# A change to a kernel

A Trainium2 kernel in raw Bass for eight cores. Each change is traced through the code before it is run; then its result is given, and at the end why.

## The inputs

From the reference program:

~~~python
kernel_name = 'mk_seq_postln_d1_jaxref_1024_9d717e'
def setup_inputs(seed: int = 0):
    np.random.seed(seed)
    _w = jnp.asarray
    def _L0_attn_setup():
        import jax, jax.numpy as jnp
        import numpy as np
        import math
        NUM_RFS = 1024
        DIM = 1024
        OUT_DIM = 1024
        B, S = (4, 2048)
        def _rfs(xw, ab, AB, gs):
            dot_products = jnp.einsum('...d,rd->...r', xw, ab[:, None] * gs)
            correction = (0.5 * jnp.sum(xw * xw, axis=-1))[..., None] * (ab * ab)
            return 1.0 / math.sqrt(NUM_RFS) * AB * jnp.exp(dot_products - correction)
        key = jax.random.key(seed)
        k1, k2, k3, k4 = jax.random.split(key, 4)
        x = jax.random.normal(k1, (B, S, DIM), dtype=jnp.float32) * 0.03
        input_weights = jax.random.normal(k2, (OUT_DIM, DIM), dtype=jnp.float32) * 0.03
        xis = jax.random.uniform(k3, (NUM_RFS,), dtype=jnp.float32) * 0.5
        proj_matrix = jax.random.normal(k4, (NUM_RFS, DIM), dtype=jnp.float32)
        return {'x': x, 'input_weights': input_weights, 'xis': xis, 'proj_matrix': proj_matrix}
    _L0_attn_in = _L0_attn_setup()
    def _L0_ffn_setup():
        import jax, jax.numpy as jnp
        import numpy as np
        DIM = 1024
        HIDDEN = 3072
        SCALE = 1.0 / 127.0
        def _dequant(w_int, dtype):
            return w_int.astype(dtype) * jnp.asarray(SCALE, dtype)
        key = jax.random.key(seed)
        k_x, k_g, k_u, k_d = jax.random.split(key, 4)
        x = jax.random.normal(k_x, (4, 2048, DIM), dtype=jnp.float32)
        w_gate = jax.random.randint(k_g, (HIDDEN, DIM), -127, 128, dtype=jnp.int32)
        w_up = jax.random.randint(k_u, (HIDDEN, DIM), -127, 128, dtype=jnp.int32)
        w_down = jax.random.randint(k_d, (DIM, HIDDEN), -127, 128, dtype=jnp.int32)
        return {'x': x, 'w_gate': w_gate, 'w_up': w_up, 'w_down': w_down}
    _L0_ffn_in = _L0_ffn_setup()
    _d = {
        "L0_attn_x": _L0_attn_in["x"],
        "L0_attn_input_weights": _L0_attn_in["input_weights"],
        "L0_attn_xis": _L0_attn_in["xis"],
        "L0_attn_proj_matrix": _L0_attn_in["proj_matrix"],
        "L0_ffn_w_gate": _L0_ffn_in["w_gate"],
        "L0_ffn_w_up": _L0_ffn_in["w_up"],
        "L0_ffn_w_down": _L0_ffn_in["w_down"],
    }
    _x0 = _d["L0_attn_x"]
    _d["L0_attn_x"] = jax.random.normal(jax.random.fold_in(jax.random.key(seed), 1), (2, 8192, 1024), dtype=_x0.dtype)
    del _x0
    return _d
~~~

## The kernel

This version passes the check below.

~~~python
import math
import numpy as np
import ml_dtypes
import concourse.bass as bass
import concourse.mybir as mybir
from concourse.bass_utils import run_bass_kernel_spmd
F32 = mybir.dt.float32
BF16 = mybir.dt.bfloat16
I8 = mybir.dt.int8
AF = mybir.ActivationFunctionType
OP = mybir.AluOpType
NCORES = 8
D = 1024
H = 3072
T = 2048
TILE = 512
NT = T // TILE
NM = T // 128
DK = D // 128
RC = D // 128
HC = H // 128
HP = HC // 2
LN32 = math.log(32.0)
KB = 1024
SLOT = 7 * 1024
A_BLOCK = {1: 4, 2: 5, 3: 0, 4: 1, 5: 6, 6: 3, 7: 2}
B_BLOCK = {1: 4, 2: 0, 3: 2, 4: 3, 5: 1, 6: 6, 7: 5}
SBUF0 = 16512
ENGINES = ("sync", "gpsimd", "vector", "scalar", "tensor")
class Prog:
    def __init__(self, nc):
        self.nc = nc
        self.q = {e: [] for e in ENGINES}
        self.sem = {}
        self.count = {}
        self.waited = {}
    def counter(self, name):
        if name not in self.sem:
            self.sem[name] = self.nc.alloc_semaphore(name)
            self.count[name] = 0
        return self.sem[name]
    def wait(self, eng, *tokens):
        for tok in tokens:
            if tok is None:
                continue
            name, val = tok
            if self.waited.get((eng, name), 0) >= val:
                continue
            self.waited[eng, name] = val
            self.q[eng].append(lambda e, h=self.sem[name], v=val: e.wait_ge(h, v))
    def run(self, eng, fn, *tokens):
        self.wait(eng, *tokens)
        self.q[eng].append(fn)
    def mark(self, eng, fn, *tokens, by=1, name=None):
        self.wait(eng, *tokens)
        name = name or "s_" + eng
        h = self.counter(name)
        self.count[name] += by
        self.q[eng].append(lambda e: fn(e).then_inc(h, by))
        return name, self.count[name]
    def dma(self, eng, name, dst, src, *tokens):
        return self.mark(eng, lambda e: e.dma_start(dst, src), *tokens, by=16, name=name)
def build_nc():
    nc = bass.Bass("TRN2", target_bir_lowering=False)
    xfm_h = nc.dram_tensor("xfm", [128, NT * 4096], F32, kind="ExternalInput")
    xtok_h = nc.dram_tensor("xtok", [T, D], F32, kind="ExternalInput")
    projT_h = nc.dram_tensor("projT", [128, 8192], F32, kind="ExternalInput")
    iwT_h = nc.dram_tensor("iwT", [128, 8192], F32, kind="ExternalInput")
    wgu_h = nc.dram_tensor("wgu", [128, HC * 2048], I8, kind="ExternalInput")
    wd_h = nc.dram_tensor("wd", [128, HC * 1024], I8, kind="ExternalInput")
    t_hbm = nc.dram_tensor("t_hbm", [128, 7, 6144], BF16, kind="Internal")
    x1_hbm = nc.dram_tensor("x1_hbm", [T, D], BF16, kind="Internal")
    xisc_h = nc.dram_tensor("xisc", [128, DK], F32, kind="ExternalInput")
    out_h = nc.dram_tensor("out", [T, D], F32, kind="ExternalOutput")
    p = Prog(nc)
    def at(name, kb, cols, dt):
        return nc.alloc_sbuf_tensor_at(name, [128, cols], dt, offset=SBUF0 + int(kb * KB))
    ident = at("ident", 0, 128, BF16)
    identsrc = at("identsrc", 0.25, 128, BF16)
    mhalf = at("mhalf", 0.5, 128, BF16)
    xisc = at("xisc_sb", 1, DK, F32)
    biasx = at("biasx", 1.0625, DK, F32)
    lnst = at("lnst", 1.125, 8 * 8, F32)
    lnst2 = at("lnst2", 1.375, 8 * 16, F32)
    proj = at("proj", 2, 8192, BF16)
    iw = at("iw", 18, 8192, BF16)
    xf = at("xf", 34, NT * 4096, BF16)
    wt = at("wt", 66, 8192, BF16)
    fe = at("fe", 82, NT * 4096, BF16)
    xtok = at("xtok_sb", 114, 4 * 1024, F32)
    sqw = at("sqw", 114, 8192, BF16)
    z1 = at("z1", 130, 3 * 1024, F32)
    sqx = at("sqx", 130, 2 * 4096, BF16)
    swbc = at("swbc", 146, 1024, F32)
    sbc = at("sbc", 150, 2 * 512, F32)
    arg = at("arg", 182, 2 * 1024, F32)
    junk = at("junk", 196, 1024, BF16)
    x1k = at("x1k", 58, 4 * 1024, BF16)
    x1t = at("x1t", 2, NT * 4096, BF16)
    xsum = at("xsum", 34, 2 * 3 * 2048, BF16)
    hact = at("hact", 58, HC * 2048, BF16)
    ring = at("ring", 154, 2 * SLOT, BF16)
    ebuf = at("ebuf", 182, 4 * 512, F32)
    wbuf = at("wbuf", 190, 4 * 512, F32)
    stage5 = at("stage5", 198, 7 * 512, BF16)
    zd = at("zd", 2, 8 * 1024, F32)
    tbuf = [at(f"tbuf{i}", kb, 6144, BF16) for i, kb in enumerate((154, 34, 178))]
    sbuf = [at(f"sbuf{i}", kb, 6144, BF16) for i, kb in enumerate((46, 166))]
    xres = at("xres", 190, 8 * 1024, BF16)
    junk2 = at("junk2", 206, 512, BF16)
    P = nc.alloc_psum_tensor("P", [128, 8 * 512], F32)
    def bank(b, n=1):
        return P[:, b * 512:(b + n) * 512]
    freed = {b: None for b in range(8)}
    t_xis = p.dma("sync", "ld_xis", xisc[:, :], xisc_h[:, :])
    t_src = p.mark("vector", lambda e: e.memset(identsrc[:, :], 1.0))
    t_half = p.mark("vector", lambda e: e.memset(mhalf[:, :], -0.5))
    t_bias = p.mark("vector", lambda e: e.tensor_scalar_add(biasx[:, :], xisc[:, :], -LN32), t_xis)
    def load(name, dst, src, *tokens):
        return p.dma("gpsimd", name, dst, src, *tokens)
    ld_x, ld_pj, ld_iw = {}, {}, {}
    def load_x(t, k):
        o = t * 4096 + k * 1024
        ld_x[t, k] = load(f"ld_x{t}{k}", xf[:, o:o + 1024], xfm_h[:, o:o + 1024])
    def load_pj(g, k):
        o = g * 4096 + k * 1024
        ld_pj[g, k] = load(f"ld_pj{g}{k}", proj[:, o:o + 1024], projT_h[:, o:o + 1024])
    for k in range(4):
        load_x(0, k)
        load_pj(0, k)
    t_ident = p.mark("gpsimd", lambda e: e.affine_select(
        ident[:, :], identsrc[:, :], [[-1, 128]], OP.is_equal, 0.0, base=0, channel_multiplier=1), t_src)
    for k in range(4):
        load_pj(1, k)
    def sums(view, toks, plan):
        out = {0: toks, 1: toks}
        for o, eng in zip((6, 4, 5, 3, 2), plan):
            one_sum(out, o, view, toks, eng)
        return out
    def one_sum(out, o, view, toks, eng):
        i, j, op = {6: (0, 2, OP.add), 4: (0, 1, OP.add), 5: (3, 1, OP.add),
                    3: (3, 0, OP.subtract), 2: (2, 1, OP.subtract)}[o]
        behind = {3: out.get(5), 2: out.get(6)}.get(o, ())
        out[o] = (p.mark(eng, lambda e: e.tensor_tensor(view(o), view(i), view(j), op), *toks, *behind),)
    def slot_block(s, i, lo=0, hi=1024):
        return ring[:, s * SLOT + i * 1024 + lo:s * SLOT + i * 1024 + hi]
    ld_stage, st_stage, stage_done = {}, {}, {}
    def stage_block(s, i, n=1):
        if s < 6:
            o = (s % 4) * 3584 + i * 512
            return ring[:, o:o + n * 512]
        return stage5[:, i * 512:(i + n) * 512]
    def stage_load(s):
        b = s % 4 if s < 6 else 4
        free = st_stage.get(s - 4 if s < 6 else s - 1 if s > 6 else None)
        ld_stage[s] = load(f"ld_stage{b}", stage_block(s, 0, 4), wd_h[:, s * 2048:(s + 1) * 2048], free)
    def stage_sums(s):
        done = sums(lambda i: stage_block(s, i), (ld_stage[s],), ["gpsimd"] * 5)
        stage_done[s] = [done[o][0] for o in (6, 4, 5, 3, 2)]
    def stage_store(s):
        b = s % 4 if s < 6 else 4
        st_stage[s] = p.dma("sync", f"st_stage{b}", t_hbm[:, :, s * 512:(s + 1) * 512],
                            stage_block(s, 0, 7).rearrange("p (k n) -> p k n", k=7), *stage_done[s])
    for t in (1, 2, 3):
        for k in range(4):
            load_x(t, k)
    for k in range(4):
        ld_iw[k] = load(f"ld_iw{k}", iw[:, k * 2048:(k + 1) * 2048], iwT_h[:, k * 2048:(k + 1) * 2048])
    for s in range(4):
        stage_load(s)
    ORDER = list(range(1, HP)) + [0]
    ld_ring, w_sum = {}, {}
    def load_ring(n, *tokens):
        s = n % 2
        ld_ring[n] = load(f"ld_ring{s}", ring[:, s * SLOT:s * SLOT + 4096],
                          wgu_h[:, ORDER[n] * 4096:(ORDER[n] + 1) * 4096], *tokens)
    def ring_sums(n, w):
        w_sum[n, w] = sums(lambda i: slot_block(n % 2, i, w * 512, w * 512 + 512), (ld_ring[n],), ["gpsimd"] * 5)
    ld_xt = {}
    z1_read = {}
    def load_xt(i):
        s = i % 4
        first = (ld_iw[3], sw_mm[0]) if i < 4 else ()
        ld_xt[i] = p.dma("sync", f"ld_xt{s}", xtok[:, s * 1024:(s + 1) * 1024],
                         xtok_h[i * 128:(i + 1) * 128, :], *first, z1_read.get(i - 4))
    s_ready, sbc_used = {}, {}
    sq_read = {}
    t_sq = {}
    def norm_x(t):
        o = (t % 2) * 4096
        for k in range(2):
            a, b = k * 2048, (k + 1) * 2048
            t_sq[t, k] = p.mark("vector", lambda e, a=a, b=b: e.tensor_tensor(
                sqx[:, o + a:o + b], xf[:, t * 4096 + a:t * 4096 + b], xf[:, t * 4096 + a:t * 4096 + b], OP.mult),
                ld_x[t, 2 * k], ld_x[t, 2 * k + 1], sq_read.get(t - 2))
    def norm_x_mm(t, b):
        o = (t % 2) * 4096
        for dk in range(DK):
            fn = lambda e, dk=dk: e.matmul(
                bank(b), mhalf[:, :], sqx[:, o + dk * 512:o + (dk + 1) * 512], start=(dk == 0), stop=(dk == DK - 1))
            if dk < DK - 1:
                p.run("tensor", fn, t_sq[t, dk // 4], t_half, freed[b])
            else:
                sq_read[t] = p.mark("tensor", fn)
        c = (t % 2) * 512
        s_ready[t] = p.mark("scalar", lambda e: e.activation(
            sbc[:, c:c + 512], bank(b), AF.Copy), sq_read[t], sbc_used.get(t - 2))
        freed[b] = s_ready[t]
    def norm_w(k):
        a, b = k * 2048, (k + 1) * 2048
        t_sq["w", k] = p.mark("vector", lambda e: e.tensor_tensor(
            sqw[:, a:b], iw[:, a:b], iw[:, a:b], OP.mult), ld_iw[k])
    unit = [0]
    arg_used = {}
    arg_n = [0]
    t_exp = {}
    def evict_exp(ps, sb, t_s, rc, width, out, t_mm):
        s = arg_n[0] % 2
        arg_n[0] += 1
        a = arg[:, s * 1024:s * 1024 + width]
        t_arg = p.mark("vector", lambda e: e.scalar_tensor_tensor(
            a, sb, xisc[:, rc:rc + 1], ps, OP.mult, OP.add), t_mm, t_s, t_xis, arg_used.get(s))
        t_out = p.mark("scalar", lambda e: e.activation(
            out, a, AF.Exp, bias=biasx[:, rc:rc + 1], scale=xisc[:, rc:rc + 1]), t_arg, t_bias)
        arg_used[s] = t_out
        return t_arg, t_out
    def feat_mm(rc, dk, t, b, g):
        lhsT = proj[:, g * 4096 + dk * 512 + (rc % 4) * 128:g * 4096 + dk * 512 + (rc % 4) * 128 + 128]
        rhs = xf[:, t * 4096 + dk * 512:t * 4096 + (dk + 1) * 512]
        fn = lambda e: e.matmul(bank(b), lhsT, rhs, start=(dk == 0), stop=(dk == DK - 1))
        w = (ld_x[t, dk // 2], ld_pj[g, dk // 2], freed[b] if dk == 0 else None)
        if dk == DK - 1:
            return p.mark("tensor", fn, *w)
        p.run("tensor", fn, *w)
        return None
    def feat_unit(t, g, mid=None):
        b0 = 4 * (unit[0] % 2)
        unit[0] += 1
        toks = {}
        for dk in range(DK):
            if dk == 6 and mid is not None:
                mid((b0 + 7) % 8)
            for j in range(4):
                toks[j] = feat_mm(4 * g + j, dk, t, b0 + j, g)
        return b0, toks
    def feat_evict(t, g, b0, toks):
        for j in range(4):
            rc = 4 * g + j
            o = (t % 2) * 512
            freed[b0 + j], t_exp[t, rc] = evict_exp(
                bank(b0 + j), sbc[:, o:o + 512], s_ready[t], rc, 512,
                fe[:, t * 4096 + rc * 512:t * 4096 + (rc + 1) * 512], toks[j])
            sbc_used[t] = freed[b0 + j]
    t_wexp = {}
    def w_mm(rc, dk, oh, b):
        lhsT = proj[:, (rc // 4) * 4096 + dk * 512 + (rc % 4) * 128:(rc // 4) * 4096 + dk * 512 + (rc % 4) * 128 + 128]
        rhs = iw[:, dk * 1024 + oh * 512:dk * 1024 + (oh + 1) * 512]
        fn = lambda e: e.matmul(bank(b), lhsT, rhs, start=(dk == 0), stop=(dk == DK - 1))
        w = (ld_iw[dk // 2], freed[b] if dk == 0 else None)
        if dk == DK - 1:
            return p.mark("tensor", fn, *w)
        p.run("tensor", fn, *w)
        return None
    def w_unit(n, mid=None):
        b0 = 4 * (unit[0] % 2)
        unit[0] += 1
        toks = {}
        for dk in range(DK):
            for j in range(2):
                for oh in range(2):
                    toks[j] = w_mm(2 * n + j, dk, oh, b0 + 2 * j + oh)
        if mid is not None:
            mid((b0 + 4) % 8 + 2)
        return b0, toks
    sw_ready = [None]
    def w_evict(n, b0, toks):
        for j in range(2):
            rc = 2 * n + j
            t_arg, t_wexp[rc] = evict_exp(bank(b0 + 2 * j, 2), swbc[:, :], sw_ready[0], rc, 1024,
                                          wt[:, rc * 1024:(rc + 1) * 1024], toks[j])
            freed[b0 + 2 * j] = freed[b0 + 2 * j + 1] = t_arg
    sw_mm = [None]
    def norm_w_mm(b):
        for dk in range(DK):
            for h in range(2):
                fn = lambda e, dk=dk, h=h: e.matmul(
                    bank(b + h), mhalf[:, :], sqw[:, dk * 1024 + h * 512:dk * 1024 + (h + 1) * 512],
                    start=(dk == 0), stop=(dk == DK - 1))
                if dk < DK - 1 or h == 0:
                    p.run("tensor", fn, t_sq["w", dk // 2], freed[b + h])
                else:
                    sw_mm[0] = p.mark("tensor", fn)
        sw_ready[0] = p.mark("scalar", lambda e: e.activation(swbc[:, :], bank(b, 2), AF.Copy), sw_mm[0])
        freed[b] = freed[b + 1] = sw_ready[0]
    norm_x(0)
    u = feat_unit(0, 0)
    norm_x_mm(0, 7)
    feat_evict(0, 0, *u)
    norm_x(1)
    u = feat_unit(0, 1)
    feat_evict(0, 1, *u)
    u = feat_unit(1, 0, mid=lambda b: norm_x_mm(1, b))
    norm_x(2)
    feat_evict(1, 0, *u)
    u = feat_unit(1, 1)
    norm_x(3)
    feat_evict(1, 1, *u)
    u = feat_unit(2, 0, mid=lambda b: norm_x_mm(2, b))
    feat_evict(2, 0, *u)
    norm_w(0)
    norm_w(1)
    u = feat_unit(2, 1)
    feat_evict(2, 1, *u)
    norm_w(2)
    norm_w(3)
    u = feat_unit(3, 0, mid=lambda b: norm_x_mm(3, b))
    feat_evict(3, 0, *u)
    for n in range(4):
        u = w_unit(n, mid=norm_w_mm if n == 0 else None)
        if n == 0:
            for i in range(4):
                load_xt(i)
        w_evict(n, *u)
    for s in range(6):
        stage_sums(s)
        stage_store(s)
        if s < 2:
            stage_load(s + 4)
    for n in (1, 0):
        load_ring(n, *[st_stage[s] for s in ((2, 3) if n == 1 else (4, 5))])
        for w in range(2):
            ring_sums(n, w)
    u = feat_unit(3, 1)
    feat_evict(3, 1, *u)
    t_mm1 = ("s_tensor", p.count["s_tensor"])
    ln_done = {}
    def ln_stats(n, z, t_z):
        c = 8 * (n % 8)
        col = lambda j: lnst[:, c + j:c + j + 1]
        t_m = p.mark("vector", lambda e: e.tensor_scalar_mul(col(1), col(0), -1.0 / D), t_z)
        t_m2 = p.mark("vector", lambda e: e.scalar_tensor_tensor(
            col(2), col(1), -1.0, col(1), OP.mult, OP.mult), t_m)
        t_v = p.mark("vector", lambda e: e.tensor_scalar_add(col(3), col(2), 1e-5), t_m2)
        t_s = p.mark("scalar", lambda e: e.activation(junk[:, :], z, AF.Square, accum_out=col(4)), t_z)
        t_l = p.mark("scalar", lambda e: e.activation(
            col(5), col(4), AF.Ln, bias=col(3), scale=1.0 / D), t_v, t_s)
        t_r = p.mark("scalar", lambda e: e.activation(col(6), col(5), AF.Exp, scale=-0.5), t_l)
        return col(1), col(6), t_r
    def attn_mm(i, oh, rc, b):
        t, m = divmod(i, 4)
        lhsT = fe[:, t * 4096 + rc * 512 + m * 128:t * 4096 + rc * 512 + (m + 1) * 128]
        rhs = wt[:, rc * 1024 + oh * 512:rc * 1024 + (oh + 1) * 512]
        fn = lambda e: e.matmul(bank(b), lhsT, rhs, start=(rc == 0), stop=(rc == RC - 1))
        w = (t_exp[t, rc], t_wexp[rc], freed[b] if rc == 0 else None)
        if rc == RC - 1 and oh == 1:
            return p.mark("tensor", fn, *w)
        p.run("tensor", fn, *w)
        return None
    ln1 = {}
    def attn(i, between=None):
        b0 = 2 * ((i + 2) % 3)
        for rc in range(RC):
            for oh in range(2):
                tok = attn_mm(i, oh, rc, b0 + oh)
        s = i % 3
        z = z1[:, s * 1024:(s + 1) * 1024]
        xt = xtok[:, (i % 4) * 1024:(i % 4 + 1) * 1024]
        c = 8 * (i % 8)
        t_z = p.mark("vector", lambda e: e.scalar_tensor_tensor(
            z, bank(b0, 2), 1.0, xt, OP.mult, OP.add, accum_out=lnst[:, c:c + 1]),
            tok, ld_xt[i], ln1.get(i - 3))
        freed[b0] = freed[b0 + 1] = t_z
        z1_read[i] = t_z
        if i + 4 < NM:
            load_xt(i + 4)
        negm, rstd, t_r = ln_stats(i, z, t_z)
        if between is not None:
            between()
        o = (i % 4) * 1024
        ln1[i] = p.mark("vector", lambda e: e.tensor_scalar(
            x1k[:, o:o + 1024], z, negm, rstd, OP.add, OP.mult), t_r, t_mm1, turned.get(i - 4), st_x1.get(i - 4))
        st_x1[i] = p.dma("sync", f"st_x1{i % 4}", x1_hbm[i * 128:(i + 1) * 128, :], x1k[:, o:o + 1024], ln1[i])
    t_x1t, turned, st_x1 = {}, {}, {}
    def turn(i, b):
        t, m = divmod(i, 4)
        pt = bank(b).bitcast(BF16)
        for dk in range(DK):
            fn = lambda e, dk=dk: e.transpose(
                pt[:, dk * 128:(dk + 1) * 128], x1k[:, (i % 4) * 1024 + dk * 128:(i % 4) * 1024 + (dk + 1) * 128], ident[:, :])
            if dk == DK - 1:
                tok = p.mark("tensor", fn)
            else:
                p.run("tensor", fn, ln1[i], t_ident, freed[b] if dk == 0 else None)
        turned[i] = tok
        dst = x1t[:, t * 4096:(t + 1) * 4096].rearrange("p (dk n) -> p dk n", dk=DK)[:, :, m * 128:(m + 1) * 128]
        src = pt.rearrange("p (dk n) -> p dk n", dk=DK)
        t_x1t[i] = freed[b] = p.mark("scalar", lambda e: e.activation(dst, src, AF.Copy), tok, t_mm1)
    x_op = {}
    def x_block(pr, i):
        if i < 4:
            row, col = ((0, 0), (1, 1), (0, 1), (1, 0))[i]
            o = (2 * pr + col) * 4096 + row * 2048
            return x1t[:, o:o + 2048]
        o = (pr * 3 + i - 4) * 2048
        return xsum[:, o:o + 2048]
    def x_sum(pr, o):
        toks = tuple(t_x1t[i] for i in range(8 * pr, 8 * pr + 8)) + (t_mm1,)
        out = x_op.setdefault(pr, {0: toks, 1: toks})
        one_sum(out, o, lambda i: x_block(pr, i), toks, "vector")
    x_todo = [5, 3, 4, 6, 2]
    def x_sum_next():
        x_sum(0, x_todo.pop(0))
    for i in range(NM):
        attn(i, x_sum_next if 10 <= i < 15 else None)
        if i >= 2:
            turn(i - 2, 6 + i % 2)
    t_h = {}
    eb_free, wb_free = {}, {}
    unit_pe = {}
    def hslot(s, half, tile):
        o = s * 4096 + half * 2048 + tile * 512
        return hact[:, o:o + 512]
    def product(k, n, pr, w, b, start, stop, *tokens):
        i, j = A_BLOCK[k], B_BLOCK[k]
        for dk in range(4):
            lhsT = slot_block(n % 2, i, w * 512 + dk * 128, w * 512 + (dk + 1) * 128)
            rhs = x_block(pr, j)[:, dk * 512:(dk + 1) * 512]
            fn = lambda e, dk=dk, lhsT=lhsT, rhs=rhs: e.matmul(
                bank(b), lhsT, rhs, start=(start and dk == 0), stop=(stop and dk == 3),
                skip_group_check=not start)
            if dk == 3:
                return p.mark("tensor", fn)
            p.run("tensor", fn, *w_sum[n, w][i], *x_op[pr][j], *tokens)
    def gate_up(u, n, pr, w):
        s = ORDER[n]
        bB, bC, bA, bZ = range(4 * w, 4 * w + 4)
        sc = 1.0 if w == 0 else 1.0 / 16129.0
        par = w * 2 + u % 2
        eb = ebuf[:, par * 512:(par + 1) * 512]
        wb = wbuf[:, par * 512:(par + 1) * 512]
        t4 = product(4, n, pr, w, bB, True, True, freed[bB])
        c4 = p.mark("scalar", lambda e: e.activation(eb, bank(bB), AF.Copy, scale=sc), t4, eb_free.get(par))
        t5 = product(5, n, pr, w, bC, True, True, freed[bC])
        e1 = p.mark("vector", lambda e: e.scalar_tensor_tensor(eb, bank(bC), -sc, eb, OP.mult, OP.add), t5, c4)
        t1 = product(1, n, pr, w, bA, True, True, freed[bA])
        e2 = p.mark("vector", lambda e: e.scalar_tensor_tensor(eb, bank(bA), sc, eb, OP.mult, OP.add), t1, e1)
        t6 = product(6, n, pr, w, bZ, True, True, freed[bZ])
        w1 = p.mark("vector", lambda e: e.scalar_tensor_tensor(
            wb, bank(bZ), sc, eb, OP.mult, OP.add), t6, e2, wb_free.get(par))
        freed[bZ] = w1
        t2 = product(2, n, pr, w, bB, False, True, c4)
        t3 = product(3, n, pr, w, bC, False, True, e1)
        t7 = product(7, n, pr, w, bA, True, True, e2)
        unit_pe[u] = t7
        h = {(i, j): hslot(s, i, 2 * pr + j) for i in range(2) for j in range(2)}
        late = (ln1[NM - 1],) + (tuple(st_x1[i] for i in range(NM - 4, NM)) + (turned[NM - 1],) if s == 0 else ())
        if w == 0:
            def silu(i, j, src, *tokens):
                return p.mark("scalar", lambda e: e.activation(h[i, j], src, AF.Silu, scale=1.0 / 127.0), *tokens)
            g21 = silu(1, 0, bank(bB), t2, *late)
            w2 = p.mark("vector", lambda e: e.scalar_tensor_tensor(wb, bank(bC), sc, wb, OP.mult, OP.add), t3, w1)
            g12 = silu(0, 1, bank(bC), t3, w2)
            w3 = p.mark("vector", lambda e: e.scalar_tensor_tensor(
                wb, bank(bB), -sc, wb, OP.mult, OP.add), t2, g21, w2)
            e3 = p.mark("vector", lambda e: e.scalar_tensor_tensor(eb, bank(bA), sc, eb, OP.mult, OP.add), t7, w1)
            wb_free[par] = silu(1, 1, wb, w3)
            eb_free[par] = silu(0, 0, eb, e3)
            freed[bB], freed[bC], freed[bA] = w3, g12, e3
            t_h[u] = eb_free[par]
            return
        sg = t_h[u]
        def mult(i, j, b, *tokens):
            return p.mark("vector", lambda e: e.scalar_tensor_tensor(
                h[i, j], bank(b), sc, h[i, j], OP.mult, OP.mult), sg, *tokens)
        h21 = mult(1, 0, bB, t2)
        w2 = p.mark("vector", lambda e: e.scalar_tensor_tensor(wb, bank(bC), sc, wb, OP.mult, OP.add), t3, w1)
        w3 = p.mark("vector", lambda e: e.scalar_tensor_tensor(wb, bank(bB), -sc, wb, OP.mult, OP.add), t2, w2)
        h12 = mult(0, 1, bC, t3)
        e3 = p.mark("vector", lambda e: e.scalar_tensor_tensor(eb, bank(bA), sc, eb, OP.mult, OP.add), t7, w1)
        wb_free[par] = p.mark("gpsimd", lambda e: e.tensor_tensor(h[1, 1], wb, h[1, 1], OP.mult), w3, sg)
        eb_free[par] = p.mark("gpsimd", lambda e: e.tensor_tensor(h[0, 0], eb, h[0, 0], OP.mult), e3, sg)
        freed[bB], freed[bC], freed[bA] = w3, h12, e3
        t_h[u] = (e3, eb_free[par])
    units = [(0, 0), (1, 0), (0, 1), (1, 1)] + [(n, pr) for n in range(2, HP) for pr in range(2)]
    for u, (n, pr) in enumerate(units):
        gate_up(u, n, pr, 0)
        if u == 0:
            turn(NM - 2, 6)
        if u == 1:
            x_sum(1, 3)
            x_sum(1, 4)
        gate_up(u, n, pr, 1)
        if u == 0:
            turn(NM - 1, 3)
            x_sum(1, 5)
        if u == 1:
            x_sum(1, 6)
            x_sum(1, 2)
        if pr == 1:
            s = {0: 6, 1: 7, 3: 8, 5: 9, 7: 10, 9: 11}.get(n)
            if n + 2 < HP:
                load_ring(n + 2, unit_pe[u])
            if s is not None:
                stage_load(s)
            if n + 2 < HP:
                for w in range(2):
                    ring_sums(n + 2, w)
            if s is not None:
                stage_sums(s)
                stage_store(s)
    SEQ = (4, 5, 1, 3, 7, 2, 6)
    last = len(units) - 1
    ld_t, t_pe = {}, {}
    def load_t(i):
        b = i % 3
        first = {0: (unit_pe[last - 2],), 1: (unit_pe[last - 1],),
                 2: (unit_pe[last], *t_h[last])}.get(i, ())
        ld_t[i] = p.dma("sync" if i < 3 else "scalar", f"ld_t{b}", tbuf[b][:, :], t_hbm[:, B_BLOCK[SEQ[i % 7]], :],
                        *first, t_pe.get(i - 3), *st_stage.values())
    ld_xr = {}
    xr_done = {}
    def xr(row, m):
        o = ((1 - row) * 4096 if row else 0) + m * 1024
        o = row * 4096 + m * 1024
        return xres[:, o:o + 1024]
    def load_xr(pr, row, m):
        i = 8 * pr + 4 * row + m
        behind = (st_stage[11],) if row else (unit_pe[last], *t_h[last])
        ld_xr[pr, row, m] = p.dma("sync", f"ld_xr{row}{m}", xr(row, m), x1_hbm[i * 128:(i + 1) * 128, :],
                                  st_x1[i], *(behind if pr == 0 else (xr_done[0, m],)))
    for m in range(4):
        load_xr(0, 1, m)
    load_t(0)
    load_t(1)
    for m in range(4):
        load_xr(0, 0, m)
    load_t(2)
    s_op = {}
    s_used = {}
    def h_block(pr, i):
        row, col = ((0, 0), (1, 1), (0, 1), (1, 0))[i]
        return hact[:, :].rearrange("p (s h t n) -> p s h t n", s=HP, h=2, t=4)[:, :, col, 2 * pr + row, :]
    def s_sum(pr, o):
        i, j, op = {6: (0, 2, OP.add), 4: (0, 1, OP.add), 5: (3, 1, OP.add),
                    3: (3, 0, OP.subtract), 2: (2, 1, OP.subtract)}[o]
        if o < 4:
            dst = h_block(pr, o)
            behind = s_op[pr, {3: 5, 2: 6}[o]]
        else:
            b = o % 2 if o != 4 else 1
            b = {6: 0, 4: 1, 5: 0}[o]
            dst = sbuf[b][:, :].rearrange("p (s n) -> p s n", s=HP)
            behind = s_used.get(b) or unit_pe[last]
        a, c = h_block(pr, i), h_block(pr, j)
        s_op[pr, o] = p.mark("vector", lambda e: e.tensor_tensor(dst, a, c, op), behind, *h_done[pr])
    h_done = {0: t_h[last - 1], 1: t_h[last]}
    def s_view(pr, o):
        if o < 4:
            return h_block(pr, o)
        return sbuf[{6: 0, 4: 1, 5: 0}[o]][:, :].rearrange("p (s n) -> p s n", s=HP)
    def zq(row, col, m):
        o = m * 2048 + row * 1024 + col * 512
        return zd[:, o:o + 512]
    st_out = {}
    part = {}
    def lcol(row, m, j):
        c = 16 * (4 * row + m) + j
        return lnst2[:, c:c + 1]
    junk_used = [None]
    def square_half(row, col, m, tok):
        junk_used[0] = p.mark("scalar", lambda e: e.activation(
            junk2[:, :], zq(row, col, m), AF.Square, accum_out=lcol(row, m, 2 + col)), tok, junk_used[0])
        return junk_used[0]
    def norm_out(pr, row, m, t_a, t_early, early, late):
        col = lambda j: lcol(row, m, j)
        t_e = p.mark("vector", lambda e: e.tensor_scalar(
            col(4), col(2 + early), 1.0 / D, 1e-5, OP.mult, OP.add), t_early)
        t_q = square_half(row, late, m, t_a)
        t_m = p.mark("vector", lambda e: e.tensor_scalar(col(5), col(0), col(1), 1.0 / D, OP.add, OP.mult), t_a)
        t_n = p.mark("vector", lambda e: e.tensor_scalar(col(6), col(0), col(1), -1.0 / D, OP.add, OP.mult), t_a)
        t_v = p.mark("vector", lambda e: e.scalar_tensor_tensor(
            col(7), col(6), col(5), col(4), OP.mult, OP.add), t_n, t_e)
        t_l = p.mark("scalar", lambda e: e.activation(
            col(8), col(2 + late), AF.Ln, bias=col(7), scale=1.0 / D), t_v, t_q)
        t_r = p.mark("scalar", lambda e: e.activation(col(9), col(8), AF.Exp, scale=-0.5), t_l)
        z = zd[:, m * 2048 + row * 1024:m * 2048 + (row + 1) * 1024]
        t_o = p.mark("vector", lambda e: e.tensor_scalar(z, z, col(6), col(9), OP.add, OP.mult), t_r)
        i = 8 * pr + 4 * row + m
        st_out[pr, row, m] = p.dma("sync", f"st{row}{m}", out_h[i * 128:(i + 1) * 128, :], z, t_o)
    def add(out, b, sc, other, acc, *tokens):
        if acc is None:
            return p.mark("vector", lambda e: e.scalar_tensor_tensor(
                out, bank(b), sc, other, OP.mult, OP.add), *tokens)
        return p.mark("vector", lambda e: e.scalar_tensor_tensor(
            out, bank(b), sc, other, OP.mult, OP.add, accum_out=acc), *tokens)
    def pool(out, a, c, op, *tokens):
        return p.mark("gpsimd", lambda e: e.tensor_tensor(out, a, c, op), *tokens)
    zt = {}
    def down_evict(pr, k, m, b, tok):
        z11, z12, z21, z22 = zq(0, 0, m), zq(0, 1, m), zq(1, 0, m), zq(1, 1, m)
        x0, x1 = xr(0, m), xr(1, m)
        if k == 4:
            zt[m] = {21: add(z21, b, 1.0, x1[:, 0:512], None, tok, ld_xr[pr, 1, m], st_out.get((pr - 1, 1, m)))}
            freed[b] = zt[m][21]
            return
        q = zt[m]
        if k == 5:
            q[12] = add(z12, b, 1.0, x0[:, 512:1024], None, tok, ld_xr[pr, 0, m], st_out.get((pr - 1, 0, m)))
            q[11] = add(z11, b, -1.0, z21, None, q[21])
            freed[b] = q[11]
        elif k == 1:
            q[11] = freed[b] = add(z11, b, 1.0, z11, None, tok, q[11])
        elif k == 3:
            q[12] = freed[b] = add(z12, b, 1.0, z12, lcol(0, m, 1), tok, q[12])
            q["q12"] = square_half(0, 1, m, q[12])
            q[22] = pool(z22, z11, z12, OP.add, q[11], q[12])
            t = pool(z11, z11, x0[:, 0:512], OP.add, q[22])
            q[11] = pool(z11, z11, x1[:, 0:512], OP.subtract, t)
            t = pool(z22, z22, x0[:, 512:1024], OP.subtract, q[22])
            q[22] = xr_done[pr, m] = pool(z22, z22, x1[:, 512:1024], OP.add, t)
        elif k == 7:
            q[11] = freed[b] = add(z11, b, 1.0, z11, lcol(0, m, 0), tok, q[11])
            norm_out(pr, 0, m, q[11], q["q12"], 1, 0)
        elif k == 2:
            q[21] = freed[b] = add(z21, b, 1.0, z21, lcol(1, m, 0), tok, q[21])
            q["q21"] = square_half(1, 0, m, q[21])
            q[22] = pool(z22, z22, z21, OP.subtract, q[22], q[21])
        else:
            q[22] = freed[b] = add(z22, b, 1.0, z22, lcol(1, m, 1), tok, q[22])
            norm_out(pr, 1, m, q[22], q["q21"], 0, 1)
    def down(i):
        pr, k = i // 7, SEQ[i % 7]
        o = A_BLOCK[k]
        ready = s_op[pr, o] if o > 1 else None
        view = s_view(pr, o)
        t_b = tbuf[i % 3]
        for m in range(4):
            b = (4 * i + m) % 8
            for s in range(HP):
                lhsT = view[:, s, m * 128:(m + 1) * 128]
                rhs = t_b[:, s * 512:(s + 1) * 512]
                fn = lambda e, lhsT=lhsT, rhs=rhs, s=s, b=b: e.matmul(
                    bank(b), lhsT, rhs, start=(s == 0), stop=(s == HP - 1))
                if s == HP - 1:
                    tok = p.mark("tensor", fn)
                elif s == 0:
                    p.run("tensor", fn, ld_t[i], ready, *h_done[pr], freed[b])
                else:
                    p.run("tensor", fn)
            down_evict(pr, k, m, b, tok)
        t_pe[i] = tok
        if o in (6, 4, 5):
            s_used[{6: 0, 4: 1, 5: 0}[o]] = tok
        if i + 3 < 14:
            load_t(i + 3)
    s_sum(0, 6)
    for i in range(14):
        pr, k = i // 7, SEQ[i % 7]
        down(i)
        if k == 4:
            s_sum(pr, 4)
        elif k == 5:
            s_sum(pr, 2)
        elif k == 1:
            s_sum(pr, 5)
        elif k == 3:
            s_sum(pr, 3)
        elif k == 2 and pr == 0:
            s_sum(1, 6)
            for m in range(4):
                load_xr(1, 1, m)
                load_xr(1, 0, m)
    p.wait("sync", *st_out.values())
    with nc.Block() as block:
        @block.sync
        def _(e):
            for f in p.q["sync"]:
                f(e)
        @block.gpsimd
        def _(e):
            for f in p.q["gpsimd"]:
                f(e)
        @block.vector
        def _(e):
            for f in p.q["vector"]:
                f(e)
        @block.scalar
        def _(e):
            for f in p.q["scalar"]:
                f(e)
        @block.tensor
        def _(e):
            for f in p.q["tensor"]:
                f(e)
    return nc
_NC_CACHE = None
def _get_nc():
    global _NC_CACHE
    if _NC_CACHE is None:
        _NC_CACHE = build_nc()
    return _NC_CACHE
def kernel(L0_attn_x, L0_attn_input_weights, L0_attn_xis, L0_attn_proj_matrix,
           L0_ffn_w_gate, L0_ffn_w_up, L0_ffn_w_down):
    x = np.asarray(L0_attn_x, dtype=np.float32)
    iw = np.asarray(L0_attn_input_weights, dtype=np.float32)
    xis = np.asarray(L0_attn_xis, dtype=np.float32)
    proj = np.asarray(L0_attn_proj_matrix, dtype=np.float32)
    wg = np.asarray(L0_ffn_w_gate, dtype=np.int32)
    wu = np.asarray(L0_ffn_w_up, dtype=np.int32)
    wd = np.asarray(L0_ffn_w_down, dtype=np.int32)
    def pack(mT, nchunk):
        f = mT.shape[1]
        return np.ascontiguousarray(
            mT.reshape(nchunk, 128, f).transpose(1, 0, 2).reshape(128, nchunk * f))
    xr = x.reshape(16384, D)
    xfmT = xr.T
    projT = np.ascontiguousarray(
        proj.T.reshape(DK, 128, 2, 512).transpose(1, 2, 0, 3).reshape(128, 8192))
    iwT = pack(np.ascontiguousarray(iw.T), DK)
    quads = ((0, 0), (1, 1), (0, 1), (1, 0))
    gu = np.stack([wg.astype(np.int8), wu.astype(np.int8)]).reshape(2, 2, HP, 128, 2, 4, 128)
    gu = np.stack([gu[:, i, :, :, j] for i, j in quads])
    wgu = np.ascontiguousarray(gu.transpose(5, 2, 0, 1, 4, 3).reshape(128, HC * 2048))
    wdq = wd.T.astype(np.int8).reshape(2, HP, 128, 2, 512)
    wdq = np.stack([wdq[i, :, :, j] for i, j in quads])
    wdT = np.ascontiguousarray(wdq.transpose(2, 1, 0, 3).reshape(128, HC * 1024))
    xisc = np.ascontiguousarray(xis.reshape(DK, 128).T)
    in_maps = []
    for c in range(NCORES):
        xfc = xfmT[:, c * T:(c + 1) * T].reshape(DK, 128, NT, TILE)
        xfc = np.ascontiguousarray(
            xfc.transpose(1, 2, 0, 3).reshape(128, NT * 4096))
        in_maps.append(dict(
            xfm=xfc, xtok=np.ascontiguousarray(xr[c * T:(c + 1) * T]),
            projT=projT, iwT=iwT, wgu=wgu, wd=wdT, xisc=xisc))
    nc = _get_nc()
    res = run_bass_kernel_spmd(nc, in_maps, core_ids=list(range(NCORES)))
    out = np.concatenate([res.results[c]["out"] for c in range(NCORES)], axis=0)
    return out.reshape(2, 8192, D)
~~~

## The check

Each version is built for the chip and then run in the instruction-level simulator with its race detector on. The run must end, and the outputs must be finite and agree with the reference within bounds. A version can fail by a data race, a semaphore race, a deadlock, NaN or inf, wrong values, a read of memory that it has not written, or a refusal by the build. The simulator fills memory that was never written with NaN and refuses most reads of bytes that still belong to an earlier tile.

## Change 1, to the kernel above

~~~diff
--- before.py
+++ after.py
@@ -94,15 +94,16 @@
     swbc = at("swbc", 146, 1024, F32)
     sbc = at("sbc", 150, 2 * 512, F32)
     arg = at("arg", 182, 2 * 1024, F32)
-    junk = at("junk", 196, 1024, BF16)
+    junk = at("junk", 205, 1024, BF16)
     x1k = at("x1k", 58, 4 * 1024, BF16)
     x1t = at("x1t", 2, NT * 4096, BF16)
     xsum = at("xsum", 34, 2 * 3 * 2048, BF16)
     hact = at("hact", 58, HC * 2048, BF16)
+    zh = at("zh", 58, HC * 1024, F32)
     ring = at("ring", 154, 2 * SLOT, BF16)
     ebuf = at("ebuf", 182, 4 * 512, F32)
     wbuf = at("wbuf", 190, 4 * 512, F32)
-    stage5 = at("stage5", 198, 7 * 512, BF16)
+    stage = [at(f"stage{i}", kb, 7 * 512, BF16) for i, kb in enumerate((198, 190))]
     zd = at("zd", 2, 8 * 1024, F32)
     tbuf = [at(f"tbuf{i}", kb, 6144, BF16) for i, kb in enumerate((154, 34, 178))]
     sbuf = [at(f"sbuf{i}", kb, 6144, BF16) for i, kb in enumerate((46, 166))]
@@ -145,28 +146,26 @@
     def slot_block(s, i, lo=0, hi=1024):
         return ring[:, s * SLOT + i * 1024 + lo:s * SLOT + i * 1024 + hi]
     ld_stage, st_stage, stage_done = {}, {}, {}
-    def stage_block(s, i, n=1):
-        if s < 6:
-            o = (s % 4) * 3584 + i * 512
-            return ring[:, o:o + n * 512]
-        return stage5[:, i * 512:(i + n) * 512]
+    def stage_buf(s):
+        return s % 2 if s < 4 else 0
     def stage_load(s):
-        b = s % 4 if s < 6 else 4
-        free = st_stage.get(s - 4 if s < 6 else s - 1 if s > 6 else None)
-        ld_stage[s] = load(f"ld_stage{b}", stage_block(s, 0, 4), wd_h[:, s * 2048:(s + 1) * 2048], free)
+        b = stage_buf(s)
+        free = st_stage.get(s - 2 if s < 5 else s - 1)
+        ld_stage[s] = load(f"ld_stage{b}", stage[b][:, 0:2048], wd_h[:, s * 2048:(s + 1) * 2048], free)
     def stage_sums(s):
-        done = sums(lambda i: stage_block(s, i), (ld_stage[s],), ["gpsimd"] * 5)
+        b = stage[stage_buf(s)]
+        done = sums(lambda i: b[:, i * 512:(i + 1) * 512], (ld_stage[s],), ["gpsimd"] * 5)
         stage_done[s] = [done[o][0] for o in (6, 4, 5, 3, 2)]
     def stage_store(s):
-        b = s % 4 if s < 6 else 4
-        st_stage[s] = p.dma("sync", f"st_stage{b}", t_hbm[:, :, s * 512:(s + 1) * 512],
-                            stage_block(s, 0, 7).rearrange("p (k n) -> p k n", k=7), *stage_done[s])
+        b = stage_buf(s)
+        st_stage[s] = p.dma("gpsimd" if s < 4 else "sync", f"st_stage{s if s < 4 else 4}", t_hbm[:, :, s * 512:(s + 1) * 512],
+                            stage[b][:, :].rearrange("p (k n) -> p k n", k=7), *stage_done[s])
     for t in (1, 2, 3):
         for k in range(4):
             load_x(t, k)
     for k in range(4):
         ld_iw[k] = load(f"ld_iw{k}", iw[:, k * 2048:(k + 1) * 2048], iwT_h[:, k * 2048:(k + 1) * 2048])
-    for s in range(4):
+    for s in range(2):
         stage_load(s)
     ORDER = list(range(1, HP)) + [0]
     ld_ring, w_sum = {}, {}
@@ -176,6 +175,8 @@
                           wgu_h[:, ORDER[n] * 4096:(ORDER[n] + 1) * 4096], *tokens)
     def ring_sums(n, w):
         w_sum[n, w] = sums(lambda i: slot_block(n % 2, i, w * 512, w * 512 + 512), (ld_ring[n],), ["gpsimd"] * 5)
+    for n in range(2):
+        load_ring(n)
     ld_xt = {}
     z1_read = {}
     def load_xt(i):
@@ -321,15 +322,16 @@
             for i in range(4):
                 load_xt(i)
         w_evict(n, *u)
-    for s in range(6):
+    for s in range(2):
         stage_sums(s)
         stage_store(s)
-        if s < 2:
-            stage_load(s + 4)
-    for n in (1, 0):
-        load_ring(n, *[st_stage[s] for s in ((2, 3) if n == 1 else (4, 5))])
+    for n in range(2):
         for w in range(2):
             ring_sums(n, w)
+        stage_load(n + 2)
+    for s in range(2, 4):
+        stage_sums(s)
+        stage_store(s)
     u = feat_unit(3, 1)
     feat_evict(3, 1, *u)
     t_mm1 = ("s_tensor", p.count["s_tensor"])
@@ -446,7 +448,7 @@
         e2 = p.mark("vector", lambda e: e.scalar_tensor_tensor(eb, bank(bA), sc, eb, OP.mult, OP.add), t1, e1)
         t6 = product(6, n, pr, w, bZ, True, True, freed[bZ])
         w1 = p.mark("vector", lambda e: e.scalar_tensor_tensor(
-            wb, bank(bZ), sc, eb, OP.mult, OP.add), t6, e2, wb_free.get(par))
+            wb, bank(bZ), sc, eb, OP.mult, OP.add), t6, e2, wb_free.get(par), st_stage[3])
         freed[bZ] = w1
         t2 = product(2, n, pr, w, bB, False, True, c4)
         t3 = product(3, n, pr, w, bC, False, True, e1)
@@ -497,17 +499,17 @@
             x_sum(1, 6)
             x_sum(1, 2)
         if pr == 1:
-            s = {0: 6, 1: 7, 3: 8, 5: 9, 7: 10, 9: 11}.get(n)
+            s = n + 2 if 2 <= n < 10 else None
             if n + 2 < HP:
                 load_ring(n + 2, unit_pe[u])
             if s is not None:
-                stage_load(s)
+                stage_sums(s)
+                stage_store(s)
             if n + 2 < HP:
                 for w in range(2):
                     ring_sums(n + 2, w)
-            if s is not None:
-                stage_sums(s)
-                stage_store(s)
+            if 1 <= n < 9:
+                stage_load(n + 3)
     SEQ = (4, 5, 1, 3, 7, 2, 6)
     last = len(units) - 1
     ld_t, t_pe = {}, {}
@@ -515,7 +517,7 @@
         b = i % 3
         first = {0: (unit_pe[last - 2],), 1: (unit_pe[last - 1],),
                  2: (unit_pe[last], *t_h[last])}.get(i, ())
-        ld_t[i] = p.dma("sync" if i < 3 else "scalar", f"ld_t{b}", tbuf[b][:, :], t_hbm[:, B_BLOCK[SEQ[i % 7]], :],
+        ld_t[i] = p.dma("sync", f"ld_t{b}", tbuf[b][:, :], t_hbm[:, B_BLOCK[SEQ[i % 7]], :],
                         *first, t_pe.get(i - 3), *st_stage.values())
     ld_xr = {}
     xr_done = {}
@@ -558,24 +560,32 @@
         if o < 4:
             return h_block(pr, o)
         return sbuf[{6: 0, 4: 1, 5: 0}[o]][:, :].rearrange("p (s n) -> p s n", s=HP)
-    def zq(row, col, m):
-        o = m * 2048 + row * 1024 + col * 512
-        return zd[:, o:o + 512]
+    def zrow(pr, row, m):
+        if pr == 0:
+            o = m * 2048 + row * 1024
+            return zd[:, o:o + 1024].rearrange("p (c n) -> p c n", c=2)
+        seg = zh[:, :].rearrange("p (s g n) -> p s g n", s=HP, g=4)
+        if row == 0:
+            return seg[:, 4 + 2 * m:6 + 2 * m, 2, :]
+        o = m * 2048 + 1024
+        return zh[:, o:o + 2 * 1024 - 512].rearrange("p (c n) -> p c n", c=3)[:, 0:3:2, :]
+    def zq(pr, row, col, m):
+        return zrow(pr, row, m)[:, col, :]
     st_out = {}
     part = {}
     def lcol(row, m, j):
         c = 16 * (4 * row + m) + j
         return lnst2[:, c:c + 1]
     junk_used = [None]
-    def square_half(row, col, m, tok):
+    def square_half(pr, row, col, m, tok):
         junk_used[0] = p.mark("scalar", lambda e: e.activation(
-            junk2[:, :], zq(row, col, m), AF.Square, accum_out=lcol(row, m, 2 + col)), tok, junk_used[0])
+            junk2[:, :], zq(pr, row, col, m), AF.Square, accum_out=lcol(row, m, 2 + col)), tok, junk_used[0])
         return junk_used[0]
     def norm_out(pr, row, m, t_a, t_early, early, late):
         col = lambda j: lcol(row, m, j)
         t_e = p.mark("vector", lambda e: e.tensor_scalar(
             col(4), col(2 + early), 1.0 / D, 1e-5, OP.mult, OP.add), t_early)
-        t_q = square_half(row, late, m, t_a)
+        t_q = square_half(pr, row, late, m, t_a)
         t_m = p.mark("vector", lambda e: e.tensor_scalar(col(5), col(0), col(1), 1.0 / D, OP.add, OP.mult), t_a)
         t_n = p.mark("vector", lambda e: e.tensor_scalar(col(6), col(0), col(1), -1.0 / D, OP.add, OP.mult), t_a)
         t_v = p.mark("vector", lambda e: e.scalar_tensor_tensor(
@@ -583,10 +593,10 @@
         t_l = p.mark("scalar", lambda e: e.activation(
             col(8), col(2 + late), AF.Ln, bias=col(7), scale=1.0 / D), t_v, t_q)
         t_r = p.mark("scalar", lambda e: e.activation(col(9), col(8), AF.Exp, scale=-0.5), t_l)
-        z = zd[:, m * 2048 + row * 1024:m * 2048 + (row + 1) * 1024]
+        z = zrow(pr, row, m)
         t_o = p.mark("vector", lambda e: e.tensor_scalar(z, z, col(6), col(9), OP.add, OP.mult), t_r)
         i = 8 * pr + 4 * row + m
-        st_out[pr, row, m] = p.dma("sync", f"st{row}{m}", out_h[i * 128:(i + 1) * 128, :], z, t_o)
+        st_out[pr, row, m] = p.dma("sync", f"st{row}{m}", out_h[i * 128:(i + 1) * 128, :].rearrange("p (c n) -> p c n", c=2), z, t_o)
     def add(out, b, sc, other, acc, *tokens):
         if acc is None:
             return p.mark("vector", lambda e: e.scalar_tensor_tensor(
@@ -597,33 +607,35 @@
         return p.mark("gpsimd", lambda e: e.tensor_tensor(out, a, c, op), *tokens)
     zt = {}
     def down_evict(pr, k, m, b, tok):
-        z11, z12, z21, z22 = zq(0, 0, m), zq(0, 1, m), zq(1, 0, m), zq(1, 1, m)
+        z11, z12, z21, z22 = [zq(pr, i, j, m) for i in range(2) for j in range(2)]
         x0, x1 = xr(0, m), xr(1, m)
         if k == 4:
-            zt[m] = {21: add(z21, b, 1.0, x1[:, 0:512], None, tok, ld_xr[pr, 1, m], st_out.get((pr - 1, 1, m)))}
+            left = (t_pe[4], s_op[0, 5]) if pr else ()
+            zt[m] = {21: add(z21, b, 1.0, x1[:, 0:512], None, tok, ld_xr[pr, 1, m], *left)}
             freed[b] = zt[m][21]
             return
         q = zt[m]
         if k == 5:
-            q[12] = add(z12, b, 1.0, x0[:, 512:1024], None, tok, ld_xr[pr, 0, m], st_out.get((pr - 1, 0, m)))
+            q[12] = add(z12, b, 1.0, x0[:, 512:1024], None, tok, ld_xr[pr, 0, m])
             q[11] = add(z11, b, -1.0, z21, None, q[21])
             freed[b] = q[11]
+            q[22] = pool(z22, x1[:, 512:1024], x0[:, 512:1024], OP.subtract, ld_xr[pr, 0, m], ld_xr[pr, 1, m],
+                         t_pe[6] if pr else None)
         elif k == 1:
             q[11] = freed[b] = add(z11, b, 1.0, z11, None, tok, q[11])
+            q[22] = pool(z22, z22, z11, OP.add, q[22], q[11])
+            t = pool(z11, z11, x0[:, 0:512], OP.add, q[22])
+            q[11] = xr_done[pr, m] = pool(z11, z11, x1[:, 0:512], OP.subtract, t)
         elif k == 3:
             q[12] = freed[b] = add(z12, b, 1.0, z12, lcol(0, m, 1), tok, q[12])
-            q["q12"] = square_half(0, 1, m, q[12])
-            q[22] = pool(z22, z11, z12, OP.add, q[11], q[12])
-            t = pool(z11, z11, x0[:, 0:512], OP.add, q[22])
-            q[11] = pool(z11, z11, x1[:, 0:512], OP.subtract, t)
-            t = pool(z22, z22, x0[:, 512:1024], OP.subtract, q[22])
-            q[22] = xr_done[pr, m] = pool(z22, z22, x1[:, 512:1024], OP.add, t)
+            q["q12"] = square_half(pr, 0, 1, m, q[12])
+            q[22] = pool(z22, z22, z12, OP.add, q[22], q[12])
         elif k == 7:
             q[11] = freed[b] = add(z11, b, 1.0, z11, lcol(0, m, 0), tok, q[11])
             norm_out(pr, 0, m, q[11], q["q12"], 1, 0)
         elif k == 2:
             q[21] = freed[b] = add(z21, b, 1.0, z21, lcol(1, m, 0), tok, q[21])
-            q["q21"] = square_half(1, 0, m, q[21])
+            q["q21"] = square_half(pr, 1, 0, m, q[21])
             q[22] = pool(z22, z22, z21, OP.subtract, q[22], q[21])
         else:
             q[22] = freed[b] = add(z22, b, 1.0, z22, lcol(1, m, 1), tok, q[22])
@@ -647,12 +659,13 @@
                     p.run("tensor", fn, ld_t[i], ready, *h_done[pr], freed[b])
                 else:
                     p.run("tensor", fn)
+            if m == 3:
+                t_pe[i] = tok
+                if i + 3 < 14:
+                    load_t(i + 3)
             down_evict(pr, k, m, b, tok)
-        t_pe[i] = tok
         if o in (6, 4, 5):
             s_used[{6: 0, 4: 1, 5: 0}[o]] = tok
-        if i + 3 < 14:
-            load_t(i + 3)
     s_sum(0, 6)
     for i in range(14):
         pr, k = i // 7, SEQ[i % 7]
@@ -665,11 +678,12 @@
             s_sum(pr, 5)
         elif k == 3:
             s_sum(pr, 3)
+            if pr == 0:
+                for m in range(4):
+                    load_xr(1, 1, m)
+                    load_xr(1, 0, m)
         elif k == 2 and pr == 0:
             s_sum(1, 6)
-            for m in range(4):
-                load_xr(1, 1, m)
-                load_xr(1, 0, m)
     p.wait("sync", *st_out.values())
     with nc.Block() as block:
         @block.sync
~~~

### Trace

1. Hunks in order.
- `junk` moves from 196 to 205 KiB; new F32 alias `zh` over `hact` (58 KiB); `stage5` becomes `stage0` (198–205) and `stage1` (190–197).
- Staging uses two buffers; stores 0–3 go on gpsimd with `st_stage0..3`, later ones on sync with `st_stage4`.
- Ring slots 0 and 1 are loaded early without tokens.
- The prologue handles stages 0–3.
- `w1` also waits `st_stage[3]`.
- The unit loop sums stages 4–11 and loads them one trip earlier.
- All `load_t` go on sync.
- `zrow`/`zq` place pr=1 results in `zh`; `norm_out` and the store use 3-D views.
- `down_evict` changes waits and reorders the pool arithmetic.
- `load_t(i+3)` is issued before the m=3 eviction; `load_xr(1, ...)` moves to k==3.

2. Space. `junk` is 1024 bf16 = 2 KiB, 205–207 KiB; `junk2` is 206–207. The end is 16512 + 207·1024 = 228480 bytes, the same as the old end, under 229376. `junk` and `junk2` now share 206–207. Both are written only by ScalarE. The first `square_half` waits `q[12]`, a VectorE token issued after `ln1[15]`, which waited `t_r` and through it `t_s`. That pair is ordered. `zh` is 24576 F32 = 96 KiB, 58–154, equal to `hact`.

3. Staging. `free = st_stage.get(s - 2 if s < 5 else s - 1)`. s=2 waits store 0 (buffer 0), s=3 waits store 1 (buffer 1), s=4 waits store 2 (buffer 0), and s≥5 waits store s−1. Both s=2 and s=3 are loaded after `stage_store(0)` and `stage_store(1)`, so the tokens exist. In the loop: n=1 loads 4; n=2 sums and stores 4, then loads 5; n=8 loads 11; n=9 stores 11. On `st_stage4`, store s+1 follows load s+1, which waited store s, so one DMA is in flight. `ld_stage0` increments are chained the same way. `stage1` (190–197) overlaps `wbuf` (190–198); `w1` waits `st_stage[3]`, the last reader of buffer 1. `arg` is 182–190 and does not touch it. `xres` (190–206) row 1 lies at 198–206; its load waits `st_stage[11]`. It also covers `junk` 205–206; store 11 follows `load_ring(11, unit_pe[u])` on gpsimd, and those matmuls follow `ln1`, so the last `junk` write is earlier. Row 0 waits `t_h[last]`, later than `w1`.

4. Ring. It occupies 154–182 KiB and nothing else uses that range in the prologue now; `sbc` ends at 154. The tokenless loads are first writes, and `ring_sums` wait `ld_ring[n]`.

5. `load_t` on sync. `load_t(i+3)` waits `t_pe[i]`, set just before. Sync order for i=4 (k=7): `st_out` m=0..2, `load_t(7)`, `st_out` m=3. `load_xr(1, ·, m)` is issued after down(3), behind `load_t(6)`, and waits `xr_done[0, m]`, the gpsimd token from k=1 (i=2). Down(4) needs `ld_t[4]`, issued earlier. No cycle forms. Are all pr=0 readers of `xres` covered? The k=4 and k=5 VectorE reads precede the k=1 `q[11]`, which `pool(z22, z22, z11, ...)` waits. The k=5 pool read gives `q[22]`, waited by the same op. The chain through `t` ends at `xr_done`. Covered.

6. Arithmetic. Old z22 = z11 + z12 − x0b + x1b, with z11 taken before its x correction and z12 including x0b. New: x1b − x0b, plus z11 at k=1 before the correction (`t` waits `q[22]`), plus z12 at k=3. Same sum. z11 gets +x0a − x1a before k=7, which waits `q[11]`. Question: is the k=3 pool read of z12 ordered before the in-place `t_o` on row 0 at k=7? `t_o` waits `t_r` ← `t_v`, `t_q` ← `q[11]`. `q[11]` at k=7 waited the gpsimd token from k=1. In the old code that gpsimd token came after the pool read of z12 through `q[22]` → `t` → `q[11]`. That link is now gone.

7. Following it for pr=0. The read is `q[22] = pool(z22, z22, z12, OP.add, q[22], q[12])` at i=3. The write is `tensor_scalar(z, z, col(6), col(9), ...)` on `zrow(0, 0, m)`, which covers z11 and z12, at i=4. In the down stage VectorE's gpsimd waits so far are `h_done` and, for each m, the k=1 token. Gpsimd order: k=1 ops for m=0..3, then k=3 ops for m=0..3. The highest value VectorE has waited is the k=1, m=3 token, lower than every k=3 token. Does TensorE carry it? Down(4) waits `ld_t[4]`, `s_op[0, 2]` (VectorE), `h_done` and `freed[b]` (VectorE), none later on gpsimd. ScalarE waits only VectorE and its own tokens here. Sync's `xr_done` waits are k=1 tokens. VectorE first waits the k=3 result at k=6, through `q[22]` of k=2. So a GpSimd read of z12 and a VectorE write of z12 have no semaphore between them, for every m and both pr. The Trainium skill, "Trainium Architecture — The Big Picture", states that the engines are ordered only by semaphores and that unsynced access to the same memory is a hazard.

8. The `zh` views. In `hact`, slot s is 4096 bf16 = 1024·2 F32 columns, so `seg` has n = 24576/48 = 512, and g=0 holds h=0 tiles 0–1, g=2 holds h=1 tiles 0–1: pr=0 data. g=1 and g=3 hold tiles 2–3, the pr=1 data. Row 0: `seg[:, 4+2m:6+2m, 2, :]`, s=4..11, g=2, shape [2, 512], pr=0 bytes. Row 1: `o = m * 2048 + 1024`, 1536 columns, c=3, picks 0 and 2: columns o..o+512 (s=m, g=2) and o+1024..o+1536 (s=m+1, g=0). For m=3 that is 7168–7680 and 8192–8704. All in bounds, disjoint, pr=0 bytes.

9. Readers of those bytes. h=1 pr=0 is `h_block` 1 and 2. Block 2 is read by matmuls at k=7 (i=4), block 1 at k=2 (`A_BLOCK[2]`=5 uses `sbuf`; `A_BLOCK[4]`=1 is i=0), and by `s_sum` 4, 2 and 5. `left = (t_pe[4], s_op[0, 5])` covers them; z11 and z12 follow on VectorE. h=0 is blocks 0 and 3, read at i=3 and i=6; the z22 write waits `t_pe[6]`, whose matmuls waited `s_op[0, 3]`. Closed. The dropped `st_out` waits are unneeded because pr=1 no longer writes `zd`. `st{row}{m}` for pr=1: sync does not wait the pr=0 store before issuing the second, but the only wait is the final value 32.

10. Build risk. The stepped slice `[:, 0:3:2, :]` is a new form, and `zh` is a new F32 alias over bf16 `hact`; dim 0 stays the partition, later steps stay inside the row. Whether the builder accepts the step is not shown. Reads under `zh` follow writes under `zh`: z21 at k=4, z12 and z11 at k=5, z22 at k=5.

11. Weighing. Staging, ring, sync order and `zh` placement close. The write-after-read on z12 between the k=3 pool add and the row-0 `t_o` at k=7 has no ordering on any schedule, first met at pr=0, m=0. The forecast is a data race reported by the detector.

Verdict before the run: it fails with a data race (chance of passing: 7 in 100).

### Result

The version failed with a data race.

~~~text
RaceCondition: Single-core race (core 0)
WRITE(zd_73) without proper synchronization with prior op READ(zd_73) which is Pool instruction #306, but this WRITE is only synchronized with Pool instructions through #296.
Prior Instruction I-792 :  PL TensorTensor out=[dt.float32@zd_73_set+1536:[[8192, 128], [1, 512]]] in=[dt.float32@zd_73_set+1536:[[8192, 128], [1, 512]], dt.float32@zd_73_set+512:[[8192, 128], [1, 512]]] op=AluOpType.add  update:S[s_gpsimd]++1
Current Instruction I-2180 : DVE TensorScalarPtr out=[dt.float32@zd_73_set:[[8192, 128], [1, 1024]]] in=[dt.float32@zd_73_set:[[8192, 128], [1, 1024]], dt.float32@lnst2_49_set+6:[[128, 128], [1, 1]], dt.float32@lnst2_49_set+9:[[128, 128], [1, 1]]] op0=AluOpType.add reverse0=False op1=AluOpType.mult reverse1=False apply_transpose=False is_tensor_scalar_addr=False is_scalar_tensor_tensor=False is_tensor_tensor_scan=False negate_second_output=False  update:S[s_vector]++1
~~~

## Trying a fix

Steps 6 and 7 found it: Pool #306 reads z12 (`zd_73_set+512`), and I-2180 is row 0's `t_o`, synchronized only through #296. `t_o` needs that read's token. The dropped `st_out` waits leave the two stores on each `st{row}{m}` with no direct wait between them.

~~~diff
--- before.py
+++ after.py
@@ -597,5 +597,6 @@
         t_o = p.mark("vector", lambda e: e.tensor_scalar(z, z, col(6), col(9), OP.add, OP.mult), t_r)
         i = 8 * pr + 4 * row + m
-        st_out[pr, row, m] = p.dma("sync", f"st{row}{m}", out_h[i * 128:(i + 1) * 128, :].rearrange("p (c n) -> p c n", c=2), z, t_o)
+        st_out[pr, row, m] = p.dma("sync", f"st{row}{m}", out_h[i * 128:(i + 1) * 128, :].rearrange("p (c n) -> p c n", c=2), z, t_o,
+                                   st_out.get((pr - 1, row, m)))
     def add(out, b, sc, other, acc, *tokens):
         if acc is None:
@@ -632,5 +633,5 @@
             q[22] = pool(z22, z22, z12, OP.add, q[22], q[12])
         elif k == 7:
-            q[11] = freed[b] = add(z11, b, 1.0, z11, lcol(0, m, 0), tok, q[11])
+            q[11] = freed[b] = add(z11, b, 1.0, z11, lcol(0, m, 0), tok, q[11], q[22])
             norm_out(pr, 0, m, q[11], q["q12"], 1, 0)
         elif k == 2:
~~~

At k=7, `q[22]` still holds the k=3 token, so the wait precedes `t_o` in both halves. Each second store follows its first one's 16 counts, and the later wait for 16 is skipped as already made. Neither wait closes a cycle, since both producers depend on earlier work only. No bytes move. What remains is the untested second half: the `zh` views and their reuse of `hact`, which recount as ordered. A pass is likely. Chance of passing: 86 in 100.

The patched version passed the check.

The run confirms that the z12 race is gone; the patched version was not run on a chip. The k==7 wait cures it but holds the add and `freed[b]` too, where `t_o` alone needed it. The store hunk meets no fault that the message reports. An increment that a `wait_ge` did not count is safe if it is ordered after that wait or after the increments that the wait counted. With the hunk the second store's increments are ordered after the sync wait for 16. The later wait for 32 counts both stores, so the kernel still ends only after both have landed.

## Why change 1 failed

The rule, from the Trainium skill, "Trainium Architecture — The Big Picture": engines order only through semaphores, and unsynced access to shared memory is a hazard. Before the change the pool read of z12 headed the chain `q[22]` → `t` → `q[11]`, which k==7 waited; the change moved that chain to k==1 and left the read outside it. A late GpSimd would add normalised z12 into z22, so the output on a chip could be wrong (not run).

The trace in hindsight. The forecast was right, and steps 6 and 7 decided it. One statement of step 7 is false for the reported pair: at the `t_o` of m=0 VectorE has waited the k=1 token of m=0, not that of m=3, because the k=7 adds of m=1..3 come later; the verdict does not change. Step 9 says that block 1 is read at k=2, but `A_BLOCK[4]`=1 makes it k=4, as its own parenthesis shows, and its list of readers of h=1 pr=0 omits `s_sum(0, 6)`, which reads block 2; `left` still covers both. Step 9 also calls the final value 32 the only wait, but `p.wait("sync", *st_out.values())` waits 16 first in the failing version. Its statement that the dropped `st_out` waits are unneeded holds for the bytes: they protect no bytes of `zd` now. Step 10's doubt is settled: the version built, and the patched version keeps `[:, 0:3:2, :]` and the `zh` alias. Its simulator pass also supports steps 2–5 and 8. The pr=1 race in step 7 was not run separately.

To carry over. When cross-engine accumulate steps are moved between stages, list each read that used to sit inside a token chain and check that a later in-place write to the same bytes still waits, directly or through a chain, on that read's token or on a later one of its engine.
